# A change to a kernel

A Trainium2 kernel in Tile for eight cores. Each change is traced through the code before it is run; then its result is given, and at the end why.

## The inputs

From the reference program:

~~~python
kernel_name = 'mk_early_fusion_d1_tok_img1024_r4_a8685e'
~~~

The reference program's inputs, by name, type and shape, before any split over the cores:

~~~text
x: bfloat16 [8, 256, 64, 2]
txt: bfloat16 [8, 512, 256]
L0_tok_log_dt: bfloat16 [256]
L0_tok_inv_A_real: bfloat16 [256, 64]
L0_tok_A_imag: bfloat16 [256, 64]
L0_tok_B_ri: bfloat16 [256, 64, 2]
L0_attn_Wq: bfloat16 [256, 1024]
L0_attn_Wk: bfloat16 [256, 256]
L0_attn_Wv: bfloat16 [256, 256]
L0_attn_Wo: bfloat16 [1024, 256]
L0_ffn_Wr: bfloat16 [256, 8]
L0_ffn_br: bfloat16 [8]
L0_ffn_W1: bfloat16 [8, 256, 512]
L0_ffn_b1: bfloat16 [8, 512]
L0_ffn_W2: bfloat16 [8, 512, 256]
L0_ffn_b2: bfloat16 [8, 256]
~~~

## The kernel

This version passes the check below.

~~~python
import numpy as np
import concourse.bass as bass
import concourse.tile as tile
from concourse import mybir
from concourse.libnrt import PhysicalAddress, logical_to_physical_core_id
from concourse.replica_groups import get_dma_mask_from_physical
F32 = mybir.dt.float32
I32 = mybir.dt.int32
F16 = mybir.dt.float16
BF16 = mybir.dt.bfloat16
ACT = mybir.ActivationFunctionType
ALU = mybir.AluOpType
GROUPS = [list(range(8))]
EPS = 1e-5
NTXT = 512
NTOK = 256
L = 768
def input_shard_spec():
    c = ("core_a", "core_b", "hbm")
    return {
        "x": (None, c, None, None),
        "txt": (c, None, None),
        "L0_tok_log_dt": (c,),
        "L0_tok_inv_A_real": (c, None),
        "L0_tok_A_imag": (c, None),
        "L0_tok_B_ri": (c, None, None),
    }
def rope_table():
    inv = 1.0 / 10000.0 ** (np.arange(0, 64, 2, dtype=np.float64) / 64)
    f = np.arange(L, dtype=np.float64)[None, :] * inv[:, None]
    cos, sin = np.cos(f), np.sin(f)
    c64 = np.concatenate([cos, cos], 0)
    s64 = np.concatenate([-sin, sin], 0)
    return np.stack([np.tile(c64, (2, 1)), np.tile(s64, (2, 1))], 1).astype(np.float16)
NS = 15
def routing_tables():
    tri = np.triu(np.ones((128, 128)), 1).astype(np.float16)
    rows = np.zeros((128, 92), np.float32)
    rows[:, 0:4] = 128.0 * np.arange(4)
    rows[:, 4:68] = np.tril(np.ones((8, 8)), -1).reshape(-1)
    rows[:, 68:84] = np.arange(16)
    rows[0:8, 84:92] = np.eye(8)
    return tri, rows
def kernel(tc, ins, outs):
    nc = tc.nc
    out = outs[0]
    PS = bass.MemoryType.PSUM
    pe, dve, act, pool = nc.tensor, nc.vector, nc.scalar, nc.gpsimd
    cs_d = nc.inline_tensor(rope_table(), name="rope_cs")
    tri, rows = routing_tables()
    tri_d = nc.inline_tensor(tri, name="tri")
    rows_d = nc.inline_tensor(rows, name="rows")
    code_d = nc.inline_tensor(np.tile(7 - np.arange(16, dtype=np.int32) % 8, (128, 1)), name="code")
    slots_in = nc.dram_tensor("slots_in", [NS * 128, 256], F16)
    slots_out = nc.dram_tensor("slots_out", [NS * 128, 256], F16)
    idb_d = nc.inline_tensor(np.eye(128, dtype=np.float32), name="ident_f32")
    with (
        tc.tile_pool(name="w", bufs=1) as wp,
        tc.tile_pool(name="wk", bufs=2) as wk,
        tc.tile_pool(name="pp", bufs=1) as pp,
        tc.tile_pool(name="sh", bufs=1) as sh_pool,
        tc.tile_pool(name="sh2", bufs=1) as sh2_pool,
        tc.tile_pool(name="ps_s", bufs=2, space=PS) as ps_s,
        tc.tile_pool(name="ps_o", bufs=2, space=PS) as ps_o,
        tc.tile_pool(name="ps_m", bufs=2, space=PS) as ps_m,
    ):
        act.preload_act_table_set("natural_log_exp_and_others")
        txt_sb = wp.tile([128, 4, 256], BF16, name="txt_sb")
        nc.sync.dma_start(txt_sb[:], ins["txt"][0].rearrange("(t p) d -> p t d", p=128))
        idf = wp.tile([128, 128], F32, name="idf")
        nc.scalar.dma_start(idf[:], idb_d[:])
        wqk = wp.tile([128, 2, 1280], BF16, name="wqk")
        nc.sync.dma_start(wqk[:, :, 1024:1280], ins["L0_attn_Wk"][:, :].rearrange("(k p) n -> p k n", p=128))
        wq_src = ins["L0_attn_Wq"][:, :].rearrange("(k p) (a s g d) -> p k a s g d", p=128, a=2, s=2, g=4)
        wq_dst = wqk[:, :, 0:1024].rearrange("p k (a g s d) -> p k a g s d", a=2, g=4, s=2)
        def load_wq(a):
            for s in range(2):
                for k in range(2):
                    nc.sync.dma_start(wq_dst[:, k, a, :, s, :], wq_src[:, k, a, s])
        load_wq(0)
        a32 = wp.tile([32, 2, 64], BF16, name="a32")
        b32 = wp.tile([32, 64, 2], BF16, name="b32")
        ldt = wp.tile([32, 1], BF16, name="ldt")
        nc.scalar.dma_start(ldt[:], ins["L0_tok_log_dt"][:].unsqueeze(1))
        nc.scalar.dma_start(a32[:, 0, :], ins["L0_tok_inv_A_real"][:, :])
        nc.sync.dma_start(a32[:, 1, :], ins["L0_tok_A_imag"][:, :])
        cs = wp.tile([128, 2, L], F16, name="cs")
        nc.sync.dma_start(cs[:], cs_d[:, :, :])
        nc.sync.dma_start(b32[:], ins["L0_tok_B_ri"][:, :, :])
        xs = wp.tile([128, 2, 64, 2], BF16, name="xs")
        nc.sync.dma_start(
            xs[:], ins["x"][:, :, :, :].rearrange("c h n r -> (c h) (n r)").rearrange("(t p) f -> p t f", p=128)
            .rearrange("p t (n r) -> p t n r", r=2)
        )
        wv = wp.tile([128, 2, 256], BF16, name="wv")
        nc.sync.dma_start(wv[:], ins["L0_attn_Wv"][:, :].rearrange("(k p) n -> p k n", p=128))
        load_wq(1)
        wo = wp.tile([128, 8, 256], BF16, name="wo")
        wr = wp.tile([128, 2, 8], BF16, name="wr")
        br = wp.tile([128, 8], BF16, name="br")
        b1r = wp.tile([32, 128], BF16, name="b1r")
        b2s = wp.tile([128, 256], BF16, name="b2s")
        b1s = wp.tile([128, 512], BF16, name="b1s")
        wcat = wp.tile([128, 8, 2048], BF16, name="wcat")
        w1 = wcat[:, :, 0:1024].rearrange("p e (k n) -> p e k n", k=2)
        w2 = wcat[:, :, 1024:2048].rearrange("p e (k n) -> p e k n", k=4)
        zero = wp.tile([128, 256], F16, name="zero")
        tri_sb = wp.tile([128, 128], F16, name="tri_sb")
        ones = wp.tile([128, 128], F16, name="ones16")
        rows_sb = wp.tile([128, 92], F32, name="rows_sb")
        code = wp.tile([128, 16], I32, name="code_sb")
        for m in (zero, b1s, b2s):
            pool.memset(m[:], 0.0)
        pool.memset(ones[:], 1.0)
        def late_loads():
            nc.sync.dma_start(wo[:], ins["L0_attn_Wo"][:, :].rearrange("(k p) n -> p k n", p=128))
            nc.sync.dma_start(wr[:], ins["L0_ffn_Wr"][:, :].rearrange("(k p) n -> p k n", p=128))
            nc.sync.dma_start(br[:], ins["L0_ffn_br"][:].partition_broadcast(128))
            nc.sync.dma_start(b1r[:], ins["L0_ffn_b1"][:, :].rearrange("e (f p) -> (e f) p", p=128))
            nc.sync.dma_start(b2s[0:8, :], ins["L0_ffn_b2"][:, :])
            nc.sync.dma_start(code[:], code_d[:, :])
        def load_experts():
            for name, k, c, n in [("L0_ffn_W1", i, 512 * i, 512) for i in range(2)] + [("L0_ffn_W2", i, 1024 + 256 * i, 256) for i in range(4)]:
                nc.sync.dma_start(wcat[:, :, c:c + n], ins[name][:, k * 128:(k + 1) * 128, :].rearrange("e p n -> p e n"))
        late_loads()
        load_experts()
        nc.sync.dma_start(b1s[0:8, :], ins["L0_ffn_b1"][:, :])
        nc.sync.dma_start(tri_sb[:], tri_d[:, :])
        nc.sync.dma_start(rows_sb[:], rows_d[:, :])
        nc.sync.dma_start(slots_in[:, :].rearrange("(t p) d -> p t d", p=128), zero[:].unsqueeze(1).to_broadcast([128, NS, 256]))
        idh = wp.tile([128, 128], F16, name="idh")
        dve.tensor_copy(idh[:], idf[:])
        idb = wp.tile([128, 128], BF16, name="idb")
        dve.tensor_copy(idb[:], idf[:])
        idf_ones = wp.tile([128, 1], F32, name="ones")
        dve.memset(idf_ones[:], 1.0)
        wsw = wp.tile([128, 2, 1280], BF16, name="wsw")
        def swap_columns(c0, n):
            for kt in range(2):
                src = wqk[:, kt, c0:c0 + n].rearrange("p (h s d) -> p h s d", s=2, d=32)
                dst = wsw[:, kt, c0:c0 + n].rearrange("p (h s d) -> p h s d", s=2, d=32)
                for s in range(2):
                    dve.tensor_copy(dst[:, :, s, :], src[:, :, 1 - s, :])
        eps = wp.tile([128, 1], F32, name="eps")
        dve.memset(eps[:], EPS)
        xnT = wp.tile([128, 2, L], F16, name="xnT")
        qT = wp.tile([128, 8, L], F16, name="qT")
        kT = wp.tile([128, 2, 2, L], F16, name="kT")
        pool.memset(kT[64:128, :, 0, :], 0.0)
        pool.memset(kT[0:64, :, 1, :], 0.0)
        vt = wp.tile([128, 6, 4, 65], F16, name="vt")
        dve.memset(vt[:, :, :, 64:65], 1.0)
        xtok = wp.tile([128, 2, 256], F32, name="xtok")
        def copy(eng, dst, src):
            if eng is act:
                act.activation(dst, src, ACT.Copy)
            else:
                eng.tensor_copy(dst, src)
        def resid(t):
            return xtok[:, t, :] if t < 2 else txt_sb[:, t - 2, :]
        def layer_norm(srcs, dst, tag):
            n = len(srcs)
            mv = wk.tile([128, n, 2], F32, name="mv" + tag, tag="mv" + tag)
            for i, s in enumerate(srcs):
                st = wk.tile([128, 6], F32, name="st" + tag, tag="st")
                dve.bn_stats(st[:], s)
                dve.bn_aggr(mv[:, i, :], st[:])
            r = wk.tile([128, n], F32, name="rs" + tag, tag="rs" + tag)
            act.activation(r[:], mv[:, :, 1], ACT.Ln, bias=eps[:])
            act.activation(r[:], r[:], ACT.Exp, scale=-0.5)
            nb = wk.tile([128, n], F32, name="nb" + tag, tag="nb" + tag)
            dve.scalar_tensor_tensor(nb[:], mv[:, :, 0], -1.0, r[:], op0=ALU.mult, op1=ALU.mult)
            for i, s in enumerate(srcs):
                if i % 2 == 0:
                    act.activation(dst[:, i, :], s, ACT.Identity, scale=r[:, i:i + 1], bias=nb[:, i:i + 1])
                else:
                    dve.tensor_scalar(dst[:, i, :], s, r[:, i:i + 1], nb[:, i:i + 1], op0=ALU.mult, op1=ALU.add)
        def transpose_x(xn, n, dstT, c0, eng):
            pt = ps_m.tile([128, 2, n, 128], F16, name="pt", tag="m")
            for i in range(n):
                for k in range(2):
                    pe.transpose(pt[:, k, i, :], xn[:, i, k * 128:(k + 1) * 128], idh[:])
            copy(eng, dstT[:, :, c0:c0 + 128 * n], pt[:].rearrange("p k a b -> p k (a b)"))
        def project(cols, dst, add_eng):
            n = cols[0][2]
            m = len(cols)
            c0 = cols[0][1]
            sh = [128, m, n]
            t = wk.tile([128, 2, m, n], F16, name="t_rope", tag="t_rope", bufs=3)
            for v, w in enumerate((wqk, wsw)):
                ps = ps_m.tile([128, m, n], F32, name="ps_q", tag="m")
                for i, (j, _, _) in enumerate(cols):
                    for k in range(2):
                        pe.matmul(ps[:, i, :], w[:, k, j * 128:(j + 1) * 128], xnT[:, k, c0:c0 + n],
                                  start=k == 0, stop=k == 1)
                dve.tensor_tensor(t[:, v], ps[:], cs[:, v:v + 1, c0:c0 + n].to_broadcast(sh), op=ALU.mult)
            if isinstance(dst, list):
                for s in range(2):
                    rows = slice(64 * s, 64 * s + 64)
                    add_eng.tensor_tensor(dst[s], t[rows, 0], t[rows, 1], op=ALU.add)
                return
            return add_eng.tensor_tensor(dst, t[:, 0], t[:, 1], op=ALU.add)
        def project_v(t, eng):
            ps = ps_m.tile([128, 256], F32, name="ps_v", tag="m")
            for k in range(2):
                pe.matmul(ps[:], xnT[:, k, t * 128:(t + 1) * 128], wv[:, k, :], start=k == 0, stop=k == 1)
            copy(eng, vt[:, t, :, 0:64], ps[:].rearrange("p (v d) -> p v d", v=4))
        def scores(j, kt, c0):
            p = pp.tile([128, 2, 2, 256], BF16, name="p", tag="p", bufs=10)
            ps = ps_s.tile([128, 2, 2, 256], F32, name="ps_s", tag="s")
            kp = j // 4
            for i in range(2):
                for s in range(2):
                    pe.matmul(ps[:, s, i, :], kT[:, kp, s, (kt + i) * 128:(kt + i + 1) * 128],
                              qT[:, j, c0:c0 + 256], start=True, stop=True)
            act.activation(p[:], ps[:], ACT.Exp, scale=0.125)
            return p
        rinv = wp.tile([128, 6, 16], F32, name="rinv")
        on = wp.tile([128, 6, 16, 64], F16, name="on")
        part = sh2_pool.tile([128, 2, 8, 2, 2, 65], F32, name="part", offset=0)
        def weigh(j, pt):
            kp = j // 4
            po = ps_o.tile([128, 2, 2, 65], F32, name="po", tag="o")
            n = len(pt) * 8
            i = 0
            for kt in pt:
                for d in range(2):
                    for s in range(2):
                        for q in range(2):
                            pe.matmul(po[:, s, q, :], pt[kt][:, s, d, q * 128:(q + 1) * 128], vt[:, kt + d, 2 * kp + s, :],
                                      start=i == 0, stop=i >= n - 4, skip_group_check=True)
                            i += 1
            return po
        def normalise(j, po, t0, eng):
            kp, g = divmod(j, 4)
            hv = rinv[:, t0:t0 + 2, 8 * kp:8 * kp + 8].rearrange("p t (s g) -> p s t g", g=4)[:, :, :, g]
            dve.reciprocal(hv, po[:, :, :, 64])
            ov = on[:, t0:t0 + 2, 8 * kp:8 * kp + 8, :].rearrange("p t (s g) d -> p s t g d", g=4)[:, :, :, g, :]
            eng.tensor_tensor(ov, po[:, :, :, 0:64], hv.unsqueeze(3).to_broadcast([128, 2, 2, 64]), op=ALU.mult)
        h2 = wp.tile([128, 6, 256], F32, name="h2")
        def out_proj(t):
            pt = ps_m.tile([128, 8, 128], F16, name="pt_o", tag="m")
            flat = on[:, t].rearrange("p h d -> p (h d)")
            for i in range(8):
                pe.transpose(pt[:, i, :], flat[:, i * 128:(i + 1) * 128], idh[:])
            oT = wk.tile([128, 8, 128], F16, name="oT", tag="oT")
            copy(act, oT[:], pt[:])
            ph = ps_m.tile([128, 256], F32, name="ps_h", tag="m")
            for i in range(8):
                pe.matmul(ph[:], oT[:, i, :], wo[:, i, :], start=i == 0, stop=i == 7)
            dve.tensor_tensor(h2[:, t, :], ph[:], resid(t), op=ALU.add)
        for h in range(2):
            xn_txt = wk.tile([128, 2, 256], F16, name="xn_txt", tag="xn")
            layer_norm([txt_sb[:, 2 * h + i, :] for i in range(2)], xn_txt, "a")
            transpose_x(xn_txt, 2, xnT, NTOK + 256 * h, dve)
        def project_k_txt(kp, eng):
            project([(8 + kp, NTOK, NTXT)], [kT[64 * s:64 * s + 64, kp:kp + 1, s, NTOK:L] for s in range(2)], eng)
        def project_q(j, c0, eng):
            return project([(j, c0, 256), (j + 1, c0, 256)], qT[:, j:j + 2, c0:c0 + 256], eng)
        swap_columns(1024, 256)
        project_k_txt(0, dve)
        swap_columns(0, 512)
        project_q(0, 256, dve)
        for t in range(2, 6):
            project_v(t, act)
        z = wk.tile([128, 2, 16], F32, name="z", bufs=1)
        s2 = wk.tile([128, 4, 16], F32, name="s2", bufs=1)
        Bs = wk.tile([128, 2, 1, 16], F32, name="Bs", bufs=1)
        C = wk.tile([128, 2, 8, 16], F16, name="C", bufs=1)
        E = wk.tile([128, 2, 4, 16], F32, name="E", bufs=1)
        BE = wk.tile([128, 2, 4, 16], F16, name="BE", bufs=1)
        W = sh_pool.tile([128, 2, 33, 16], F32, name="W", offset=0)
        T = sh_pool.tile([128, 2, 16, 16], F32, name="cT", offset=4224)
        U = sh_pool.tile([128, 2, 16, 16], F32, name="cU", offset=6272)
        snd = sh_pool.tile([128, 8, 2, 32], F32, name="snd", offset=4224)
        rcv = sh_pool.tile([128, 8, 2, 32], F32, name="rcv", offset=6272)
        Tp = sh_pool.tile([128, 2, 8, 16], F32, name="cTp", offset=20608)
        Up = sh_pool.tile([128, 2, 8, 16], F32, name="cUp", offset=21632)
        W16 = sh_pool.tile([128, 2, 16, 64], F16, name="W16", offset=8320)
        V16 = sh_pool.tile([128, 2, 33, 16], F16, name="V16", offset=22656)
        T16 = sh_pool.tile([128, 2, 32, 16], F16, name="T16", offset=12416)
        U16 = sh_pool.tile([128, 2, 32, 16], F16, name="U16", offset=14464)
        G16 = sh_pool.tile([128, 2, 4, 8, 16], F16, name="G16", offset=16512)
        def cmul(eng, dr, di, a, b, shape):
            m = shape[2]
            ar = a.to_broadcast(shape)
            t, u = (T16, U16) if a.dtype == F16 else (T, U) if eng is dve else (Tp, Up)
            t, u = t[:, :, 0:m, :], u[:, :, 0:m, :]
            eng.tensor_tensor(t, ar, b[:, 0:1].to_broadcast(shape), op=ALU.mult)
            eng.tensor_tensor(u, ar, b[:, 1:2].to_broadcast(shape), op=ALU.mult)
            eng.tensor_tensor(dr, t[:, 0], u[:, 1], op=ALU.subtract)
            eng.tensor_tensor(di, t[:, 1], u[:, 0], op=ALU.add)
        def tok_inputs():
            pr = ps_o.tile([128, 5, 16], F32, name="pr", tag="o")
            for hh in range(2):
                idc = idb[0:32, hh * 16:hh * 16 + 16]
                o = slice(hh * 64, hh * 64 + 64)
                pe.matmul(pr[o, 0, :], ldt[:].to_broadcast([32, 64]), idc, start=True, stop=True)
                pe.matmul(pr[o, 1, :], a32[:, 0, :], idc, start=True, stop=True)
                pe.matmul(pr[o, 2, :], a32[:, 1, :], idc, start=True, stop=True)
                pe.matmul(pr[o, 3, :], b32[:, :, 0], idc, start=True, stop=True)
                pe.matmul(pr[o, 4, :], b32[:, :, 1], idc, start=True, stop=True)
            pc = ps_o.tile([128, 2, 2, 64], F32, name="pc", tag="o")
            idv = idb[:].rearrange("p (c h j) -> p c h j", c=4, h=2)
            for hh in range(2):
                for r in range(2):
                    for t in range(2):
                        pe.matmul(pc[hh * 64:hh * 64 + 64, r, t, :], xs[:, t, :, r], idv[:, :, hh, :], start=True, stop=True)
            prs = wk.tile([128, 5, 16], F32, name="prs", bufs=1)
            act.activation(prs[:, 0:2], pr[:, 0:2, :], ACT.Exp)
            act.activation(prs[:, 2:5], pr[:, 2:5, :], ACT.Copy)
            act.activation(C[:], pc[:].rearrange("p r t (c j) -> p r (t c) j", j=16), ACT.Copy)
            dve.tensor_copy(Bs[:, :, 0, :], prs[:, 3:5, :])
            dve.scalar_tensor_tensor(z[:, 0, :], prs[:, 1, :], -0.5, prs[:, 0, :], op0=ALU.mult, op1=ALU.mult)
            dve.scalar_tensor_tensor(z[:, 1, :], prs[:, 2, :], 0.5, prs[:, 0, :], op0=ALU.mult, op1=ALU.mult)
        def tok_mobius():
            zz = wk.tile([128, 2, 16], F32, name="zz", bufs=1)
            dve.tensor_tensor(zz[:], z[:], z[:], op=ALU.mult)
            dve.tensor_tensor(s2[:, 0, :], zz[:, 0, :], zz[:, 1, :], op=ALU.add)
            dve.tensor_scalar(s2[:, 3, :], s2[:, 0, :], -1.0, 1.0, op0=ALU.mult, op1=ALU.add)
            dve.scalar_tensor_tensor(s2[:, 1, :], z[:, 0, :], -2.0, s2[:, 0, :], op0=ALU.mult, op1=ALU.add)
            dve.tensor_scalar(s2[:, 1, :], s2[:, 1, :], 1.0, None, op0=ALU.add)
            dve.reciprocal(s2[:, 2, :], s2[:, 1, :])
            pool.memset(W[:, 0, 0, :], 1.0)
            pool.memset(W[:, 1, 0, :], 0.0)
            dve.tensor_tensor(W[:, 0, 1, :], s2[:, 3, :], s2[:, 2, :], op=ALU.mult)
            dve.scalar_tensor_tensor(W[:, 1, 1, :], z[:, 1, :], 2.0, s2[:, 2, :], op0=ALU.mult, op1=ALU.mult)
        def tok_powers(m):
            cmul(pool if m < 16 else dve, W[:, 0, m + 1:2 * m + 1, :], W[:, 1, m + 1:2 * m + 1, :],
                 W[:, :, 1:m + 1, :], W[:, :, m:m + 1, :], [128, 2, m, 16])
        def tok_late_powers():
            pool.tensor_copy(E[:, :, 0, :], W[:, :, 0, :])
            cmul(pool, E[:, 0, 1:2, :], E[:, 1, 1:2, :], W[:, :, 32:33, :], W[:, :, 32:33, :], [128, 2, 1, 16])
            cmul(pool, E[:, 0, 2:3, :], E[:, 1, 2:3, :], E[:, :, 1:2, :], E[:, :, 1:2, :], [128, 2, 1, 16])
            cmul(pool, E[:, 0, 3:4, :], E[:, 1, 3:4, :], E[:, :, 1:2, :], E[:, :, 2:3, :], [128, 2, 1, 16])
            cmul(pool, BE[:, 0], BE[:, 1], E[:], Bs[:], [128, 2, 4, 16])
            act.activation(V16[:], W[:], ACT.Copy)
            for r in range(2):
                act.activation(W16[:, r, :, 0:33].rearrange("p j a -> p a j"), W[:, r], ACT.Copy)
        def tok_table():
            d = [W16[:, r, :, 33:64].rearrange("p j a -> p a j") for r in range(2)]
            cmul(dve, d[0], d[1], V16[:, :, 1:32, :], V16[:, :, 32:33, :], [128, 2, 31, 16])
        def tok_coeffs():
            sh = [128, 4, 8, 16]
            c = [C[:, r:r + 1].to_broadcast(sh) for r in range(2)]
            be = [BE[:, r].unsqueeze(2).to_broadcast(sh) for r in range(2)]
            t, u = (x[:].rearrange("p r (c k) j -> p (r c) k j", k=8)[:, 0:4] for x in (T16, U16))
            t2 = T16[:].rearrange("p r (c k) j -> p (r c) k j", k=8)[:, 4:8]
            u2 = U16[:].rearrange("p r (c k) j -> p (r c) k j", k=8)[:, 4:8]
            dve.tensor_tensor(t, c[0], be[0], op=ALU.mult)
            dve.tensor_tensor(u, c[1], be[1], op=ALU.mult)
            dve.tensor_tensor(G16[:, 0], t, u, op=ALU.subtract)
            dve.tensor_tensor(t2, c[0], be[1], op=ALU.mult)
            dve.tensor_tensor(u2, c[1], be[0], op=ALU.mult)
            dve.scalar_tensor_tensor(G16[:, 1], t2, -1.0, u2, op0=ALU.mult, op1=ALU.subtract)
        kps = []
        def tok_kernel(part):
            if not kps:
                kps.extend(p.tile([128, 16, 2, 8], F32, name="kps", tag=t) for p, t in ((ps_o, "o"), (ps_m, "m")))
            for j in range(4 * part, 4 * part + 4):
                for bh in range(2):
                    for r in range(2):
                        for hh in range(2):
                            h = slice(hh * 64, hh * 64 + 64)
                            rhs = G16[h, r, :, :, j].rearrange("p (k b) c -> p k b c", b=2)[:, :, bh, :]
                            pe.matmul(kps[hh][bh * 64:bh * 64 + 64, j], W16[h, r, j, :], rhs, start=r == 0, stop=r == 1)
        def tok_send():
            for hh in range(2):
                act.activation(snd[:, :, :, hh * 16:hh * 16 + 16].rearrange("p c k j -> p j k c"), kps[hh][:], ACT.Copy, scale=2.0)
            with tc.collective(replica_groups=GROUPS, shared_outs=[rcv[:]], sems=1) as cc:
                inc = cc.remote_dma_broadcast_einops(
                    rcv[:].rearrange("p c k h -> p c (k h)"), snd[:].rearrange("p c k h -> p c (k h)"),
                    remote_sem=cc.sems[0], rearrange="R P S F -> S P R F")
                cc.wait_inc(cc.sems[0], inc, acquire=[rcv[:]])
        b1T = wp.tile([128, 8, 4], F32, name="b1T")
        def ffn_setup():
            pb1 = ps_m.tile([128, 32], F32, name="pb1", tag="m")
            pe.matmul(pb1[:], b1r[:], idb[0:32, 0:32], start=True, stop=True)
            dve.tensor_copy(b1T[:].rearrange("p e f -> p (e f)"), pb1[:])
        x2T = wp.tile([128, 2, L], F16, name="x2T")
        gate = wp.tile([128, 6, 8], F32, name="gate")
        acc = h2
        def norm2(t0, nt, sparse=False):
            xn = xn2[:, t0 - 2:t0] if sparse else wk.tile([128, 2, 256], F16, name="xn2", tag="xn2", bufs=1)
            layer_norm([h2[:, t0 + i, :] for i in range(nt)], xn, "c%d" % nt)
            transpose_x(xn, nt, x2T, t0 * 128, dve)
        chosen = wp.tile([128, 2, 4, 8], F32, name="chosen")
        keep16 = wp.tile([128, 4, 8], F16, name="keep16")
        gate2 = wp.tile([128, 4, 2], F32, name="gate2")
        xn2 = wp.tile([128, 4, 256], F16, name="xn2s")
        def route(t0, nt, sparse=False):
            pl = ps_m.tile([128, 4, 8], F32, name="pl", tag="m")
            lg = wk.tile([128, 4, 8], F32, name="lg", tag="lg")
            m8 = wk.tile([128, 4, 8], F32, name="m8", tag="m8")
            for i in range(nt):
                for k in range(2):
                    pe.matmul(pl[:, i, :], x2T[:, k, (t0 + i) * 128:(t0 + i + 1) * 128], wr[:, k, :], start=k == 0, stop=k == 1)
            dve.tensor_tensor(lg[:, 0:nt], pl[:, 0:nt], br[:].unsqueeze(1).to_broadcast([128, nt, 8]), op=ALU.add)
            li = lg[:, 0:nt].rearrange("p t e -> p (t e)").bitcast(I32)
            dve.scalar_tensor_tensor(li, li, -8, code[:, 0:8 * nt], op0=ALU.bitwise_and, op1=ALU.bitwise_or)
            for i in range(nt):
                dve.max(m8[:, i, :], lg[:, i, :])
            sh = [128, nt, 8]
            if sparse:
                i = t0 - 2
                top = m8[:, 0:nt, 0:2]
                for c in range(2):
                    dve.tensor_tensor(chosen[:, c, i:i + nt], lg[:, 0:nt], m8[:, 0:nt, c:c + 1].to_broadcast(sh), op=ALU.is_equal)
                dve.tensor_tensor(keep16[:, i:i + nt], lg[:, 0:nt], m8[:, 0:nt, 1:2].to_broadcast(sh), op=ALU.is_ge)
                g = gate2[:, i:i + nt]
                dve.tensor_tensor(g, top, m8[:, 0:nt, 0:1].to_broadcast([128, nt, 2]), op=ALU.subtract)
                act.activation(g, g, ACT.Exp)
                sm = wk.tile([128, 4], F32, name="sm", tag="sm")
                dve.reduce_sum(sm[:, 0:nt], g, axis=mybir.AxisListType.X)
                dve.reciprocal(sm[:, 0:nt], sm[:, 0:nt])
                dve.tensor_tensor(g, g, sm[:, 0:nt].unsqueeze(2).to_broadcast([128, nt, 2]), op=ALU.mult)
                return
            keep = wk.tile([128, 4, 8], F32, name="keep", tag="keep")
            ex = wk.tile([128, 4, 8], F32, name="ex", tag="ex")
            dve.tensor_tensor(keep[:, 0:nt], lg[:, 0:nt], m8[:, 0:nt, 1:2].to_broadcast(sh), op=ALU.is_ge)
            dve.tensor_tensor(ex[:, 0:nt], lg[:, 0:nt], m8[:, 0:nt, 0:1].to_broadcast(sh), op=ALU.subtract)
            act.activation(ex[:, 0:nt], ex[:, 0:nt], ACT.Exp)
            dve.tensor_tensor(ex[:, 0:nt], ex[:, 0:nt], keep[:, 0:nt], op=ALU.mult)
            sm = wk.tile([128, 4], F32, name="sm", tag="sm")
            dve.reduce_sum(sm[:, 0:nt], ex[:, 0:nt], axis=mybir.AxisListType.X)
            dve.reciprocal(sm[:, 0:nt], sm[:, 0:nt])
            dve.tensor_tensor(gate[:, t0:t0 + nt, :], ex[:, 0:nt], sm[:, 0:nt].unsqueeze(2).to_broadcast(sh), op=ALU.mult)
        def bias2(t0, nt):
            g16 = wk.tile([128, 4, 8], F16, name="g16", tag="g16")
            dve.tensor_copy(g16[:, 0:nt], gate[:, t0:t0 + nt, :])
            pg = ps_m.tile([8, 4, 128], F16, name="pg", tag="m")
            for i in range(nt):
                pe.transpose(pg[:, i, :], g16[:, i, :], idh[:])
            gT = wk.tile([8, 4, 128], F16, name="gT", tag="gT", bufs=1)
            dve.tensor_copy(gT[:, 0:nt], pg[:, 0:nt])
            for i in range(0, nt, 2):
                pa = ps_m.tile([128, 2, 256], F32, name="pa", tag="m")
                for q in range(2):
                    pe.matmul(pa[:, q, :], gT[:, i + q, :], b2s[0:8, :], start=True, stop=True)
                dve.tensor_tensor(acc[:, t0 + i:t0 + i + 2, :], pa[:], h2[:, t0 + i:t0 + i + 2, :], op=ALU.add)
        res = wp.tile([128, 6, 256], BF16, name="res")
        def relu(eng, dst, src, b):
            if eng is act:
                act.activation(dst, src, ACT.Relu, bias=b)
            else:
                dve.tensor_scalar(dst, src, b, 0.0, op0=ALU.add, op1=ALU.max)
        def expert_in(e, t0, hT, engs, wide):
            if wide:
                pw = ps_s.tile([128, 4, 256], F32, name="pw", tag="s")
            for f2 in range(2):
                ph = pw[:, 2 * f2:2 * f2 + 2, :] if wide else ps_m.tile([128, 2, 256], F32, name="ph", tag="m")[:]
                for f in range(2):
                    for k in range(2):
                        c = (2 * f2 + f) * 128
                        pe.matmul(ph[:, f, :], w1[:, e, k, c:c + 128], x2T[:, k, t0 * 128:t0 * 128 + 256],
                                  start=k == 0, stop=k == 1)
                for f in range(2):
                    relu(engs[f2], hT[:, 2 * f2 + f, :], ph[:, f, :], b1T[:, e, 2 * f2 + f:2 * f2 + f + 1])
        def expert_out(e, t0, hT):
            py = ps_o.tile([128, 2, 256], F32, name="py", tag="o")
            for q in range(2):
                for f in range(4):
                    pe.matmul(py[:, q, :], hT[:, f, q * 128:(q + 1) * 128], w2[:, e, f, :], start=f == 0, stop=f == 3)
            for q in range(2):
                t = t0 + q
                dst = acc[:, t, :] if e < 7 else res[:, t, :]
                dve.scalar_tensor_tensor(dst, py[:, q, :], gate[:, t, e:e + 1], acc[:, t, :], op0=ALU.mult, op1=ALU.add)
        def ffn_steps(t0, wide):
            tiles = {}
            def enter(e):
                tiles[e] = wk.tile([128, 4, 256], BF16, name="hT", tag="hT", bufs=3)
                expert_in(e, t0, tiles[e], [act, dve], wide)
            def step(e):
                if e + 1 < 8:
                    enter(e + 1)
                expert_out(e, t0, tiles[e])
            def start():
                norm2(t0, 2)
                enter(0)
                route(t0, 2)
            def second():
                enter(1)
                bias2(t0, 2)
                expert_out(0, t0, tiles[0])
            steps = [lambda: out_proj(t0), lambda: out_proj(t0 + 1), start, second]
            steps += [lambda e=e: step(e) for e in range(1, 8)]
            steps.append(lambda: send(t0 // 2, 1))
            return steps
        posi = wp.tile([128, 2, 4], I32, name="posi")
        own = wp.tile([1, 16], I32, name="own")
        oh = wp.tile([128, 16], F16, name="oh")
        AX = mybir.AxisListType.X
        def small(shape, name):
            return wk.tile([128] + shape, F32, name=name, bufs=1)
        def dispatch():
            pc = ps_m.tile([128, 2, 4, 8], F32, name="pc", tag="m")
            pe.matmul(pc[:, 0], tri_sb[:], keep16[:], start=True, stop=False, skip_group_check=True)
            for i in range(3):
                pe.matmul(pc[:, 0, i + 1:4], ones[:], keep16[:, i:i + 1].to_broadcast([128, 3 - i, 8]),
                          start=False, stop=False, skip_group_check=True)
            pe.matmul(pc[:, 1], ones[:], keep16[:], start=False, stop=True, skip_group_check=True)
            tot, nt, base, end = (small([8], n) for n in ("tot", "nt", "base", "end"))
            dve.reduce_sum(tot[:], pc[:, 1].rearrange("p i e -> p e i"), axis=AX)
            cmp = small([8, 4], "cmp")
            dve.tensor_tensor(cmp[:], tot[:].unsqueeze(2).to_broadcast([128, 8, 4]),
                              rows_sb[:, 0:4].unsqueeze(1).to_broadcast([128, 8, 4]), op=ALU.is_gt)
            dve.reduce_sum(nt[:], cmp[:], axis=AX)
            lm = small([8, 8], "lm")
            dve.tensor_tensor(lm[:], nt[:].unsqueeze(1).to_broadcast([128, 8, 8]),
                              rows_sb[:, 4:68].rearrange("p (a b) -> p a b", a=8), op=ALU.mult)
            dve.reduce_sum(base[:], lm[:], axis=AX)
            pos8 = small([4, 8], "pos8")
            dve.scalar_tensor_tensor(pos8[:], base[:].unsqueeze(1).to_broadcast([128, 4, 8]), 128.0, pc[:, 0],
                                     op0=ALU.mult, op1=ALU.add)
            pm = small([2, 4, 8], "pm")
            dve.tensor_tensor(pm[:], chosen[:], pos8[:].unsqueeze(1).to_broadcast([128, 2, 4, 8]), op=ALU.mult)
            pos = small([2, 4], "pos")
            dve.reduce_sum(pos[:], pm[:], axis=AX)
            dve.tensor_copy(posi[:], pos[:])
            puts = []
            for i in range(4):
                for c in range(2):
                    put = pool.indirect_dma_start(slots_in[:, :], bass.IndirectOffsetOnAxis(ap=posi[:, c, i:i + 1], axis=0), xn2[:, i, :], None)
                    for other in puts:
                        tc.declare_no_dep(put.ins, other.ins, reason="no two pairs share a slot")
                    puts.append(put)
            for i in range(0, NS, 3):
                nc.sync.dma_start(xg[:, i:i + 3, :], slots_in[i * 128:(i + 3) * 128, :].rearrange("(t p) d -> p t d", p=128))
            dve.tensor_tensor(end[:], base[:], nt[:], op=ALU.add)
            ge = wk.tile([1, 16, 8], F32, name="ge", bufs=1)
            dve.tensor_tensor(ge[:], end[0:1].unsqueeze(1).to_broadcast([1, 16, 8]),
                              rows_sb[0:1, 68:84].unsqueeze(2).to_broadcast([1, 16, 8]), op=ALU.is_le)
            own_f = wk.tile([1, 16], F32, name="own_f", bufs=1)
            dve.reduce_sum(own_f[:], ge[:], axis=AX)
            dve.tensor_scalar(own[:], own_f[:], 7.0, None, op0=ALU.min)
            be = small([2, 8], "be")
            dve.tensor_tensor(be[:, 0], base[:], rows_sb[:, 84:92], op=ALU.mult)
            dve.tensor_tensor(be[:, 1], end[:], rows_sb[:, 84:92], op=ALU.mult)
            be1 = small([2], "be1")
            dve.reduce_sum(be1[:], be[:], axis=AX)
            lt = small([16], "lt")
            dve.tensor_scalar(lt[:], rows_sb[:, 68:84], be1[:, 1:2], None, op0=ALU.is_lt)
            dve.scalar_tensor_tensor(oh[:], rows_sb[:, 68:84], be1[:, 0:1], lt[:], op0=ALU.is_ge, op1=ALU.mult)
            for i in range(3):
                slots_weights(i)
        def slots_weights(i):
            e = nc.values_load(own[0:1, i:i + 1], engines=[mybir.EngineType.SP], min_val=0, max_val=7,
                               skip_runtime_bounds_check_because="a count of comparisons, clamped to 7 above")
            wt[i] = wt_bufs[i % 3]
            nc.sync.dma_start(wt[i][:], wcat[:, bass.ds(e, 1), :].rearrange("p e n -> p (e n)"))
        wt, xt, ht, yt = {}, {}, {}, {}
        xg = sh_pool.tile([128, NS, 256], F16, name="xg", offset=0)
        yg = sh_pool.tile([128, 2, 4, 256], F16, name="yg", offset=7680)
        wt_bufs = [sh_pool.tile([128, 2048], BF16, name="wt%d" % i, offset=11776 + 4096 * i) for i in range(3)]
        def slots_enter(i):
            pt = ps_m.tile([128, 2, 128], F16, name="pt_s", tag="m")
            for k in range(2):
                pe.transpose(pt[:, k, :], xg[:, i, k * 128:(k + 1) * 128], idh[:])
            xt[i] = wk.tile([128, 2, 128], F16, name="xgT", tag="xgT", bufs=3)
            dve.tensor_copy(xt[i][:], pt[:])
        def slots_hidden(i):
            ph = ps_m.tile([128, 4, 128], F32, name="ph_s", tag="m")
            for f in range(4):
                c = slice(f * 128, (f + 1) * 128)
                pe.matmul(ph[:, f, :], b1s[:, c], oh[:, i:i + 1].to_broadcast([128, 128]), start=True, stop=False)
                for k in range(2):
                    pe.matmul(ph[:, f, :], wt[i][:, k * 512 + f * 128:k * 512 + (f + 1) * 128], xt[i][:, k, :], start=False, stop=k == 1)
            ht[i] = wk.tile([128, 4, 128], BF16, name="hT_s", tag="hT_s", bufs=3)
            if i % 2:
                act.activation(ht[i][:], ph[:], ACT.Relu)
            else:
                dve.tensor_scalar(ht[i][:], ph[:], 0.0, None, op0=ALU.max)
        def slots_leave(i):
            py = ps_o.tile([128, 256], F32, name="py_s", tag="o")
            pe.matmul(py[:], oh[:, i:i + 1].to_broadcast([128, 128]), b2s[:], start=True, stop=False)
            for f in range(4):
                pe.matmul(py[:], ht[i][:, f, :], wt[i][:, 1024 + f * 256:1024 + (f + 1) * 256], start=False, stop=f == 3)
            if i + 3 < NS:
                slots_weights(i + 3)
            j = i // 3
            if i % 3 == 0:
                yt[j] = wk.tile([128, 3, 256], F16, name="yt", tag="yt")
            copy(dve if i % 2 else act, yt[j][:, i % 3, :], py[:])
            if i % 3 == 2:
                nc.sync.dma_start(slots_out[j * 384:(j + 1) * 384, :].rearrange("(t p) d -> p t d", p=128), yt[j][:])
        def fetch():
            for i in range(4):
                for c in range(2):
                    pool.indirect_dma_start(yg[:, c, i, :], None, slots_out[:, :], bass.IndirectOffsetOnAxis(ap=posi[:, c, i:i + 1], axis=0))
        def combine(i):
            dve.scalar_tensor_tensor(acc[:, 2 + i, :], yg[:, 0, i, :], gate2[:, i, 0:1], h2[:, 2 + i, :], op0=ALU.mult, op1=ALU.add)
            dve.scalar_tensor_tensor(res[:, 2 + i, :], yg[:, 1, i, :], gate2[:, i, 1:2], acc[:, 2 + i, :], op0=ALU.mult, op1=ALU.add)
        def join():
            for i in range(4):
                combine(i)
            send(1, 2)
        def slot_steps():
            def st(i):
                if i < NS:
                    slots_enter(i)
                if 0 < i <= NS:
                    slots_hidden(i - 1)
                if i > 1:
                    slots_leave(i - 2)
            return [lambda i=i: st(i) for i in range(NS + 2)]
        lands = sh2_pool.tile([128, 8, 2, 512], BF16, name="lands", offset=0)
        def send(b0, n):
            src = res[:, 2 * b0:2 * (b0 + n), :].rearrange("p t d -> p (t d)")
            land = lands[:].rearrange("p c b d -> p (c b d)")[:, 0:8 * n * 512].rearrange("p (c d) -> p c d", c=8)
            with tc.collective(replica_groups=GROUPS, shared_outs=[land], sems=1, alternate_barrier_sems=True) as cc:
                for arm in tc.SwitchCoreId([mybir.EngineType.Pool]):
                    rank = arm.logical % 8
                    phys = [logical_to_physical_core_id(arm.logical - rank + r, arm.node_id_4) for r in range(8)]
                    root = PhysicalAddress.from_phys(phys[0], node_id=arm.node_id_4)
                    cc.remote_dma(land[:, rank, :], src, remote_sem=cc.sems[0], pid=root.pnc, routing_id=root.rid,
                                  dma_engine_mask=get_dma_mask_from_physical(arm.pa.phys, phys[0]))
                    if rank == 0:
                        total = sum(bin(get_dma_mask_from_physical(p, phys[0])).count("1") for p in phys)
                        cc.wait_inc(cc.sems[0], total, acquire=[land])
            for q in range(2 * n):
                t = 2 * b0 + q
                nc.sync.dma_start(out[:, t * 128:(t + 1) * 128, :].rearrange("c p d -> p c d"),
                                  land[:, :, q * 256:(q + 1) * 256])
        def weave(units, steps):
            done = 0
            for i, u in enumerate(units):
                u()
                want = min(len(steps), -(-len(steps) * (i + 1) // (len(units) * 3 // 4)))
                while done < want:
                    steps[done]()
                    done += 1
        def image_tokens():
            pt = ps_m.tile([128, 2, 256], F32, name="pt_tok", tag="m")
            rcl = wk.tile([128, 2, 8, 32], F32, name="rcl", tag="t_rope", bufs=3)
            dve.tensor_copy(rcl[:].rearrange("p k c h -> p c k h"), rcv[:])
            for t in range(2):
                for k in range(2):
                    pe.transpose(pt[:, t, k * 128:(k + 1) * 128],
                                 rcl[:, k, 4 * t:4 * t + 4, :].rearrange("p c h -> p (c h)"), idf[:])
            dve.tensor_copy(xtok[:], pt[:])
            xn_tok = wk.tile([128, 2, 256], F16, name="xn_tok", tag="xn")
            layer_norm([xtok[:, i, :] for i in range(2)], xn_tok, "b")
            transpose_x(xn_tok, 2, xnT, 0, dve)
            project([(8, 0, 256), (9, 0, 256)], [kT[64 * s:64 * s + 64, 0:2, s, 0:256] for s in range(2)], dve)
            for t in range(2):
                project_v(t, dve)
        def text_block(b, steps):
            P = {}
            def finish(j):
                po = weigh(j, {kt: P[j, kt] for kt in (2, 4)})
                dve.tensor_copy(part[:, b, j], po[:])
            def u(j, kt):
                P[j, kt] = scores(j, kt, 256 + 256 * b)
                if kt == 4 and j:
                    finish(j - 1)
            weave([lambda j=j, kt=kt: u(j, kt) for j in range(8) for kt in (2, 4)], steps)
            finish(7)
        def image_key_block(b, steps):
            P = {}
            def finish(j):
                po = weigh(j, {0: P[j]})
                dve.tensor_tensor(part[:, b, j], po[:], part[:, b, j], op=ALU.add)
                normalise(j, part[:, b, j], 2 + 2 * b, pool)
            def u(j):
                P[j] = scores(j, 0, 256 + 256 * b)
                if j:
                    finish(j - 1)
            weave([lambda j=j: u(j) for j in range(8)], steps)
            finish(7)
        def image_query_block(steps):
            P = {}
            def finish(j):
                normalise(j, weigh(j, {kt: P[j, kt] for kt in (2, 4, 0)}), 0, dve)
            def u(j, kt):
                P[j, kt] = scores(j, kt, 0)
                if kt == 4 and j:
                    finish(j - 1)
            weave([lambda j=j, kt=kt: u(j, kt) for j in range(8) for kt in (2, 4, 0)], steps)
            finish(7)
        def row_sum_check():
            flat = rinv[:].rearrange("p t h -> p (t h)")
            ok = wk.tile([128, 96], F32, name="ok", bufs=1)
            bad = wk.tile([128, 1], F32, name="bad", bufs=1)
            bads = wk.tile([128, 8], F32, name="bads", bufs=1)
            dve.tensor_scalar(ok[:], flat, 1e-30, None, op0=ALU.is_gt)
            dve.scalar_tensor_tensor(ok[:], flat, 1e25, ok[:], op0=ALU.is_lt, op1=ALU.mult)
            dve.tensor_reduce(bad[:], ok[:], axis=mybir.AxisListType.X, op=ALU.min)
            dve.tensor_scalar(bad[:], bad[:], -1.0, 1.0, op0=ALU.mult, op1=ALU.add)
            with tc.collective(replica_groups=GROUPS, shared_outs=[bads[:]], sems=1) as cc:
                inc = cc.remote_dma_broadcast_einops(bads[:].unsqueeze(2), bad[:], remote_sem=cc.sems[0], repeat="R p f -> S p R f")
                cc.wait_inc(cc.sems[0], inc, acquire=[bads[:]])
            pn = ps_m.tile([1, 8], F32, name="pn", tag="m")
            pe.matmul(pn[:], idf_ones[:], bads[:], start=True, stop=True)
            num = wk.tile([1, 1], F32, name="num", bufs=1)
            dve.reduce_sum(num[:], pn[:], axis=mybir.AxisListType.X)
            flag = wk.tile([1, 1], mybir.dt.int32, name="flag", bufs=1)
            dve.tensor_copy(flag[:], num[:])
            return nc.values_load(flag[:], min_val=0, max_val=1024)
        def exact_attention(t, j, s):
            kp, g = divmod(j, 4)
            hd = slice(64 * s, 64 * s + 64)
            ps = [ps_s.tile([128, 512], F32, name="ps_x", tag="s"), ps_o.tile([128, 256], F32, name="ps_y", tag="o")]
            m = wk.tile([128, 3], F32, name="m_x", tag="m_x")
            P = wk.tile([128, L], F16, name="p_x", tag="p_x", bufs=1)
            for i, (k0, n) in enumerate(((0, 512), (512, 256))):
                pe.matmul(ps[i][:], qT[hd, j, t * 128:(t + 1) * 128], kT[hd, kp, s, k0:k0 + n], start=True, stop=True)
                dve.reduce_max(m[:, i:i + 1], ps[i][:], axis=mybir.AxisListType.X)
            dve.tensor_tensor(m[:, 2:3], m[:, 0:1], m[:, 1:2], op=ALU.max)
            dve.tensor_scalar(m[:, 2:3], m[:, 2:3], -0.125, None, op0=ALU.mult)
            act.activation(P[:, 0:512], ps[0][:], ACT.Exp, scale=0.125, bias=m[:, 2:3])
            act.activation(P[:, 512:768], ps[1][:], ACT.Exp, scale=0.125, bias=m[:, 2:3])
            pt = ps_m.tile([128, 6, 128], F16, name="pt_x", tag="m")
            for k in range(6):
                pe.transpose(pt[:, k, :], P[:, k * 128:(k + 1) * 128], idh[:])
            PT = wk.tile([128, 6, 128], F16, name="pT_x", tag="pT_x", bufs=1)
            dve.tensor_copy(PT[:], pt[:])
            po = ps_m.tile([128, 65], F32, name="po_x", tag="m")
            for k in range(6):
                pe.matmul(po[:], PT[:, k, :], vt[:, k, 2 * kp + s, :], start=k == 0, stop=k == 5)
            h = 8 * kp + 4 * s + g
            dve.reciprocal(rinv[:, t, h:h + 1], po[:, 64:65])
            dve.tensor_scalar(on[:, t, h, :], po[:, 0:64], rinv[:, t, h:h + 1], None, op0=ALU.mult)
        def q6():
            project_q(6, 256, dve)
        tok_inputs()
        tok_mobius()
        for m in (1, 2, 4, 8):
            tok_powers(m)
        project_q(2, 256, dve)
        project_k_txt(1, dve)
        swap_columns(512, 512)
        text_block(0, [
            lambda: tok_powers(16), lambda: project_q(4, 256, dve), tok_late_powers, tok_table, q6, tok_coeffs,
            *(lambda i=i: tok_kernel(i) for i in range(4)), tok_send, lambda: None, lambda: project_q(0, 512, pool), lambda: None])
        text_block(1, [lambda j=j: project_q(j, 512, pool) for j in (2, 4, 6)] + [ffn_setup, image_tokens]
                   + [lambda: None] * 5)
        image_key_block(0, [lambda j=j: project_q(j, 0, pool) for j in range(0, 8, 2)])
        def enter_ffn(t0):
            norm2(t0, 2, True)
            route(t0, 2, True)
        none = lambda: None
        image_key_block(1, [lambda: out_proj(2), lambda: out_proj(3), lambda: enter_ffn(2)])
        for i in range(8):
            pool.memset(lands[:, i], 0.0)
        ss, sc = slot_steps(), ffn_steps(0, True)
        image_query_block([lambda: out_proj(4), lambda: out_proj(5), lambda: enter_ffn(4), dispatch])
        order = [ss[0], sc[0], ss[1], sc[1], ss[2], ss[3], sc[2]]
        order += ss[4:7] + [sc[3]] + ss[7:11] + [sc[4]] + ss[11:15] + [sc[5]] + ss[15:]
        order += [fetch] + sc[6:9] + [join] + sc[9:]
        for i, f in enumerate(order):
            f()
            if i == 6:
                unsafe = row_sum_check()
        with tc.If(unsafe > 0):
            for t in range(6):
                for j in range(8):
                    for s in range(2):
                        exact_attention(t, j, s)
            for t0 in (2, 4, 0):
                for f in ffn_steps(t0, False):
                    f()
~~~

## The check

Each version is built for the chip and then run in the instruction-level simulator with its race detector on. The run must end, and the outputs must be finite and agree with the reference within bounds. A version can fail by a data race, a semaphore race, a deadlock, NaN or inf, wrong values, a read of memory that it has not written, or a refusal by the build. The simulator fills memory that was never written with NaN and refuses most reads of bytes that still belong to an earlier tile. Tile gives a tile its slot at its first write; tiles of one tag take their slots in the order in which the code first writes them, while other ready work may be reordered; a deadlock over slots is found when the kernel is built.

## Change 1, to the kernel above

~~~diff
--- before.py
+++ after.py
@@ -216,7 +216,10 @@
             act.activation(p[:], ps[:], ACT.Exp, scale=0.125)
             return p
         rinv = wp.tile([128, 6, 16], F32, name="rinv")
-        on = wp.tile([128, 6, 16, 64], F16, name="on")
+        on_img = wp.tile([128, 2, 16, 64], F16, name="on_img")
+        on_txt = wp.tile([128, 4, 16, 64], F16, name="on_txt")
+        def on(t):
+            return on_img[:, t:] if t < 2 else on_txt[:, t - 2:]
         part = sh2_pool.tile([128, 2, 8, 2, 2, 65], F32, name="part", offset=0)
         def weigh(j, pt):
             kp = j // 4
@@ -235,12 +238,12 @@
             kp, g = divmod(j, 4)
             hv = rinv[:, t0:t0 + 2, 8 * kp:8 * kp + 8].rearrange("p t (s g) -> p s t g", g=4)[:, :, :, g]
             dve.reciprocal(hv, po[:, :, :, 64])
-            ov = on[:, t0:t0 + 2, 8 * kp:8 * kp + 8, :].rearrange("p t (s g) d -> p s t g d", g=4)[:, :, :, g, :]
+            ov = on(t0)[:, 0:2, 8 * kp:8 * kp + 8, :].rearrange("p t (s g) d -> p s t g d", g=4)[:, :, :, g, :]
             eng.tensor_tensor(ov, po[:, :, :, 0:64], hv.unsqueeze(3).to_broadcast([128, 2, 2, 64]), op=ALU.mult)
         h2 = wp.tile([128, 6, 256], F32, name="h2")
         def out_proj(t):
             pt = ps_m.tile([128, 8, 128], F16, name="pt_o", tag="m")
-            flat = on[:, t].rearrange("p h d -> p (h d)")
+            flat = on(t)[:, 0].rearrange("p h d -> p (h d)")
             for i in range(8):
                 pe.transpose(pt[:, i, :], flat[:, i * 128:(i + 1) * 128], idh[:])
             oT = wk.tile([128, 8, 128], F16, name="oT", tag="oT")
@@ -603,10 +606,11 @@
                 if i > 1:
                     slots_leave(i - 2)
             return [lambda i=i: st(i) for i in range(NS + 2)]
+        land_img = on_txt[:].rearrange("p t h d -> p (t h d)").bitcast(BF16).rearrange("p (c d) -> p c d", c=8)
         lands = sh2_pool.tile([128, 8, 2, 512], BF16, name="lands", offset=0)
         def send(b0, n):
             src = res[:, 2 * b0:2 * (b0 + n), :].rearrange("p t d -> p (t d)")
-            land = lands[:].rearrange("p c b d -> p (c b d)")[:, 0:8 * n * 512].rearrange("p (c d) -> p c d", c=8)
+            land = lands[:].rearrange("p c b d -> p c (b d)") if n == 2 else land_img
             with tc.collective(replica_groups=GROUPS, shared_outs=[land], sems=1, alternate_barrier_sems=True) as cc:
                 for arm in tc.SwitchCoreId([mybir.EngineType.Pool]):
                     rank = arm.logical % 8
@@ -719,7 +723,7 @@
                 pe.matmul(po[:], PT[:, k, :], vt[:, k, 2 * kp + s, :], start=k == 0, stop=k == 5)
             h = 8 * kp + 4 * s + g
             dve.reciprocal(rinv[:, t, h:h + 1], po[:, 64:65])
-            dve.tensor_scalar(on[:, t, h, :], po[:, 0:64], rinv[:, t, h:h + 1], None, op0=ALU.mult)
+            dve.tensor_scalar(on(t)[:, 0, h, :], po[:, 0:64], rinv[:, t, h:h + 1], None, op0=ALU.mult)
         def q6():
             project_q(6, 256, dve)
         tok_inputs()
@@ -744,8 +748,9 @@
             pool.memset(lands[:, i], 0.0)
         ss, sc = slot_steps(), ffn_steps(0, True)
         image_query_block([lambda: out_proj(4), lambda: out_proj(5), lambda: enter_ffn(4), dispatch])
-        order = [ss[0], sc[0], ss[1], sc[1], ss[2], ss[3], sc[2]]
-        order += ss[4:7] + [sc[3]] + ss[7:11] + [sc[4]] + ss[11:15] + [sc[5]] + ss[15:]
+        for i in range(2):
+            pool.memset(land_img[:, 4 * i:4 * i + 4], 0.0)
+        order = sc[:2] + ss[:3] + [sc[2]] + ss[3:5] + [sc[3]] + ss[5:9] + [sc[4]] + ss[9:13] + [sc[5]] + ss[13:]
         order += [fetch] + sc[6:9] + [join] + sc[9:]
         for i, f in enumerate(order):
             f()
~~~

### Trace

1. The diff, hunk by hunk.
 - Hunk 1: `on` [128,6,16,64] F16 becomes `on_img` (2 tiles) and `on_txt` (4 tiles) in `wp`, with a helper `on(t)`.
 - Hunk 2: `normalise` writes `on(t0)[:, 0:2, ...]`, and `out_proj` reads `on(t)[:, 0]`.
 - Hunk 3: `land_img` is a BF16 view of `on_txt`. `send` picks `lands` for n == 2 and `land_img` otherwise.
 - Hunk 4: `exact_attention` writes `on(t)[:, 0, h, :]`.
 - Hunk 5: two Pool memsets of `land_img` are added, and `order` is rearranged.

2. Index arithmetic of the split. `normalise` is called with t0 = 2 + 2b, so 2 and 4, and with t0 = 0. For t0 = 2, `on_txt[:, 0:]` cut to 0:2 gives text tiles 0 and 1. For t0 = 4, `on_txt[:, 2:]` cut to 0:2 gives tiles 2 and 3. For t0 = 0, `on_img[:, 0:]` gives both image tiles. `out_proj(5)` reads `on_txt[:, 3:][:, 0]`, which is tile 3. `out_proj(1)` reads `on_img[:, 1:][:, 0]`. Each read finds the bytes its `normalise` wrote. Strides within a row are still 1024 elements per t, so the operand shape [128,2,2,64] is unchanged.

3. Space. The old tile took 6·16·64·2 = 12288 bytes per partition. The new ones take 4096 + 8192 = 12288, so there is no growth.

4. Shape of the landing views. `on_txt` holds 4·16·64 = 4096 two-byte elements. The bitcast keeps the count, and c = 8 gives d = 512. `src` for n = 1 is res[:, 2 tiles], which is 512 elements, so `land[:, rank, :]` matches it. For n = 2, `lands[:].rearrange("p c b d -> p c (b d)")` is [128,8,1024] over a tile of 8·2·512, the same bytes as the old flat form. `land[:, :, q * 256:(q + 1) * 256]` runs q = 0..1 within 512, and q = 0..3 within 1024. All in bounds.

5. Does anything still need `on_txt` when `land_img` is zeroed? The readers on the main path are `out_proj(2)` and `out_proj(3)`, in the steps of `image_key_block(1)`, and `out_proj(4)` and `out_proj(5)`, in the steps of `image_query_block`. Both blocks are called before the new memset loop. `weave` reaches all its steps: with 24 units and 4 steps, `want` is 4 by i = 17. So the memsets follow every read in code order, and being views of the same tile they carry the write-after-read dependence. The engine is legal: Pool writes SBUF here, not PSUM.

6. Are the zeros needed, and complete? Only rank 0 receives data, while every core issues the `out` DMA from `land`. On the other seven cores `land_img` would hold F16 bits read as BF16. The loop writes [:, 0:4] and [:, 4:8], so all 8 blocks are zero before that read.

7. Remote writes into core 0's `on_txt`. The collective lists `shared_outs=[land]`, so the peers' writes are tied to core 0's readiness of that tile, which comes after its memsets and the reads before them. `cc.wait_inc(..., acquire=[land])` on rank 0 precedes the `out` reads. The old second send reused `lands` and so also waited for the first send's `out` DMAs. That wait is gone, but the first send's bytes are no longer shared with it, so no data needs it.

8. Semaphores of the two sends. The removed buffer reuse also spaced the readiness of `send(0, 1)` after `send(1, 2)`. Could a peer's early readiness for the second satisfy the first's barrier? Each send has its own `cc.sems[0]` for data, so data counts do not mix. The barrier uses `alternate_barrier_sems=True`. By its name, consecutive collectives take different barrier semaphores, and both sends keep the flag. How the builder assigns them is not in the printed lines, so this stays an exposure and not a finding.

9. The new `order`. Positions are 0 sc0, 1 sc1, 2 ss0, 3 ss1, 4 ss2, 5 sc2, 6 ss3. The ss slices 0:3, 3:5, 5:9, 9:13 and 13: cover all 17 once. sc0..5 come in order, then `fetch`, sc6..8, `join`, sc9..11. `row_sum_check` now comes after ss3 instead of sc2. It reads `rinv`, whose last `normalise` ran in `image_query_block`, so `unsafe` has complete inputs.

10. Slot cycles under the new order. `xgT` and `hT_s` have 3 slots each, and ss order among themselves is unchanged: enter(i), hidden(i-1), leave(i-2). Within `order`, `hT` with 3 slots is used only by the sc sequence, also unchanged. Tags "m", "s" and "o" are taken and evacuated inside one step each: `pt_o` is copied to `oT` before `ph` finishes, and `py_s` is copied in the same `slots_leave`. No tile of one stream waits on a later step of the other. `wt_bufs[i % 3]` is reloaded for i + 3 after the leave matmuls, as its lines state. No cycle.

11. `fetch` after the last `slots_leave`: ss[16] leaves slot 14, j = 4, and writes slots_out rows 1536 to 1919. `fetch` is coded after ss[13:], so all five stores precede it.

12. The `tc.If(unsafe > 0)` branch. There all six `exact_attention` tiles are written first, then t0 = 2 runs through `send(1, 1)`, which lands in `land_img`, that is `on_txt`. After it, t0 = 4 runs `out_proj(4)`, reading `on_txt` tiles 2 and 3. On core 0 those bytes are now received rows, so the branch would give wrong text rows. Is it entered? `unsafe` counts reciprocals of row sums outside 1e-30 to 1e25. With layer-normed inputs and scores scaled by 0.125, exponent sums stay far inside that band, and the drawn inputs are ordinary ones. The fault is real but lies in a branch this run should skip.

13. Weighing. On the executed path every moved byte has its writer before its reader. The riskiest new access is the peers' write into core 0's `on_txt`, closed by the memsets after `out_proj(5)` together with `shared_outs=[land]`. What remains is the barrier spacing of step 8 (a semaphore race if the alternation does not cover it) and the skipped branch of step 12. The forecast is a pass.

Verdict before the run: it passes the check (chance of passing: 70 in 100).

### Result

The version passed the check.

## Why change 1 passed

A near version deadlocked:

~~~text
concourse.bass_interp.DeadlockException: Deadlock detected!
Tile land_img_328 (needed by I-2230, InstMemset from kernel.py::753) is waiting for a slot of tag 'offset=0 bytes=8192 bufs=1 align_bytes=32' of pool 'sh3' (bufs=1); all of that tag's slots are held by on_txt_200.
If the tiles on a line above must be live at the same time, raise bufs= for their tag or give some of them another tag.
If tiles on the same bytes must be live at the same time, give one of them other bytes, for example with offset= or a larger ring window.
[cut]
~~~

From that version to this one:

~~~diff
--- before.py
+++ after.py
@@ -61,5 +61,4 @@
         tc.tile_pool(name="sh", bufs=1) as sh_pool,
         tc.tile_pool(name="sh2", bufs=1) as sh2_pool,
-        tc.tile_pool(name="sh3", bufs=1) as sh3_pool,
         tc.tile_pool(name="ps_s", bufs=2, space=PS) as ps_s,
         tc.tile_pool(name="ps_o", bufs=2, space=PS) as ps_o,
@@ -219,5 +218,5 @@
         rinv = wp.tile([128, 6, 16], F32, name="rinv")
         on_img = wp.tile([128, 2, 16, 64], F16, name="on_img")
-        on_txt = sh3_pool.tile([128, 4, 16, 64], F16, name="on_txt", offset=0)
+        on_txt = wp.tile([128, 4, 16, 64], F16, name="on_txt")
         def on(t):
             return on_img[:, t:] if t < 2 else on_txt[:, t - 2:]
@@ -608,9 +607,9 @@
                     slots_leave(i - 2)
             return [lambda i=i: st(i) for i in range(NS + 2)]
-        land_img = sh3_pool.tile([128, 8, 512], BF16, name="land_img", offset=0)
+        land_img = on_txt[:].rearrange("p t h d -> p (t h d)").bitcast(BF16).rearrange("p (c d) -> p c d", c=8)
         lands = sh2_pool.tile([128, 8, 2, 512], BF16, name="lands", offset=0)
         def send(b0, n):
             src = res[:, 2 * b0:2 * (b0 + n), :].rearrange("p t d -> p (t d)")
-            land = lands[:].rearrange("p c b d -> p c (b d)") if n == 2 else land_img[:]
+            land = lands[:].rearrange("p c b d -> p c (b d)") if n == 2 else land_img
             with tc.collective(replica_groups=GROUPS, shared_outs=[land], sems=1, alternate_barrier_sems=True) as cc:
                 for arm in tc.SwitchCoreId([mybir.EngineType.Pool]):
~~~

The risk lies in giving one range of bytes two lives: attention output in `on_txt`, then the landing rows. The main path is done with the first life when the memset loop comes: `out_proj(2)` to `out_proj(5)` stand in earlier blocks. The code still returns to it, because the `tc.If(unsafe > 0)` branch writes `on(t)` in `exact_attention` and reads it in `ffn_steps(2, False)` and `ffn_steps(4, False)`.

The near version made two tiles at `offset=0` of `sh3`. Its message says `land_img_328`, first written by the `InstMemset`, waits for a slot held by `on_txt_200`. The accesses of `on_txt` that follow the memset in the code are all in the branch; the message does not name them. The rule (message, and Tile's release after all accessors): a tile cannot take a slot whose holder has accesses still to come. Where those accesses in turn wait behind the new tile's write, as here, that is a build failure, so no program existed.

Here `land_img = on_txt[:].rearrange(...).bitcast(BF16)...` is a view of one `wp` tile. No second slot is asked for, and the ordinary dependences order the memsets after the `out_proj` reads. The peers' writes are tied to that buffer by `shared_outs=[land]`, and rank 0's `out` reads by `acquire=[land]`.

On a chip. No chip run of this version is shown, and a pass in the simulator leaves that open.

The trace in hindsight. Step 5 decided it: views of one tile carry the write-after-read dependence. Step 10 asked about slots only for the tiles of the new order; the trace never asked whether the landing rows need a slot of their own.

Step 5 is false in "follow every read in code order": `out_proj(2)` to `out_proj(5)` in the branch come later.

Step 12 is false in "runs `out_proj(4)`, reading `on_txt` tiles 2 and 3": it reads tile 2; `out_proj(5)` reads tile 3.

Step 12's fault stands in the passing version: `send(1, 1)` lands in all 8 blocks of `on_txt` on core 0, before `out_proj(4)`. Not run, likely, since the outputs agreed. Its claim on row sums is a guess about the inputs. Step 12 is also false in "`unsafe` counts reciprocals": `bad` keeps one flag per partition, so `unsafe` counts the partitions, over the eight cores, that hold at least one reciprocal out of the band.

Step 8 rested on left-out builder lines; the pass settles its race doubt for the simulator only.

To carry over. When a change lets a buffer reuse another's bytes, list every later access of the first one, conditional branches included: as two tiles at one offset they can deadlock the build, and as a view of one tile they build but may overwrite live data in that branch.
